# A change to a kernel

A Trainium2 kernel in raw Bass. Each change is traced through the code before it is run; then its result is given, and at the end why.

## The inputs

From the reference program:

~~~python
kernel_name = 'mk_adaln_ffn_d1_seqx_r8_26a2a9'
~~~

The reference program's inputs, by name, type and shape:

~~~text
x: float32 [32, 32, 256]
itok_B_0_7: int32 [32]
L0_cond_Wg: float32 [256, 1024]
L0_cond_Wu: float32 [256, 1024]
L0_cond_Wd: float32 [1024, 256]
L0_cond_Ag: float32 [8, 256, 16]
L0_cond_Bg: float32 [8, 16, 1024]
L0_cond_Au: float32 [8, 256, 16]
L0_cond_Bu: float32 [8, 16, 1024]
L0_cond_Ad: float32 [8, 1024, 16]
L0_cond_Bd: float32 [8, 16, 256]
L0_ffn_ln_w: float32 [256]
L0_ffn_ff_ln_w: float32 [256]
L0_ffn_wq: float32 [256, 2048]
L0_ffn_wk: float32 [256, 512]
L0_ffn_wv: float32 [256, 512]
L0_ffn_wo: float32 [2048, 256]
L0_ffn_wg: float32 [256, 16]
L0_ffn_w1: float32 [16, 256, 256]
L0_ffn_w3: float32 [16, 256, 256]
L0_ffn_w2: float32 [16, 256, 256]
~~~

## The kernel

This version passes the check below. Parts that the changes do not touch are left out, as marked.

~~~python
from contextlib import ExitStack
import numpy as np
import concourse.bass as bass
from concourse import mybir
ALU = mybir.AluOpType
ACT = mybir.ActivationFunctionType
F32 = mybir.dt.float32
F32R = mybir.dt.float32r
I32 = mybir.dt.int32
U32 = mybir.dt.uint32
AX = mybir.AxisListType
P = 128
SEQ = 32
D = 256
KD = D // P
T = 1024
NT = T // P
SPT = P // SEQ
GROUP = 512
NG = T // GROUP
TPG = GROUP // P
X_STEP, XA_STEP, ROWS_STEP = 2, 4, 12
ROUTE = (0, NT - 2, NT)
ROUTE_STEPS = 10
HID = 1024
MH = HID // P
NAD = 8
RANK = 16
HEADS, KVH, HD = 32, 8, 64
QPK = HEADS // KVH
KVP = KVH // 2
QKC = (HEADS + KVH) * HD // GROUP
NE, TOPK = 16, 4
EPS = 1e-5
SCALE = 1.0 / 8.0
WG, WU, BG, BU, WD, AD, MCOLS = 0, 256, 512, 640, 768, 1024, 1152
AG, AU, BD, HCOLS = 0, 256, 512, 768
QCHUNKS = (HEADS + 2 * KVH) * HD // GROUP
OCHUNKS = 4
ECOLS = 3 * KD * D
C_COS, C_SIN, C_MASK, C_LN, C_FF, C_EXP, C_EPS, CCOLS = 0, 64, 128, 384, 386, 388, 389, 390
def build(nc, x, seq_adapter, cond_head, cond_w, qkv_w, wo_w, gate_w, expert_w, norms, consts, out):
    with ExitStack() as ctx:
        cursor = [nc.sbuf_base + 31 & ~31]
        def sb(name, shape, dt=F32):
            size = 4 * int(np.prod(shape[1:]))
            t = nc.alloc_sbuf_tensor_at(name, shape, dt, offset=cursor[0])
# ... lines 48 to 50 left out
        def pair(name, shape):
            return sb(name + "_hi", shape, F32R), sb(name + "_lo", shape, F32R)
        def sem(name):
            return ctx.enter_context(nc.semaphore(name))
        def ps(name, shape):
            return ctx.enter_context(nc.psum_tensor(name, shape, F32))
# ... lines 57 to 108 left out
        after = cursor[0]
# ... lines 110 to 118 left out
        ew_hi, ew_lo = pair("ew", [P, 2, ECOLS])
        ew_raw = sb("ew_raw", [P, 2, ECOLS])
# ... lines 121 to 140 left out
        w_dram = nc.dram_tensor("moe_weights", (NE, NT, P), F32, kind="Internal").ap()
# ... lines 142 to 152 left out
        NCH = 1 + MH + QCHUNKS + OCHUNKS + 1
# ... lines 154 to 185 left out
        route_step, top_exp = sem("route_step"), sem("top_exp")
        eidx_done, eidx_f_done = sem("eidx_done"), sem("eidx_f_done")
        wT_full, wT_done, w_out = sem("wT_full"), sem("wT_done"), sem("w_out")
        seed_done = sem("seed_done")
        ew_raw_in = [sem(f"ew_raw_in{i}") for i in range(2)]
        ew_lo_done = sem("ew_lo_done")
        ew_hi_in = [sem(f"ew_hi_in{i}") for i in range(2)]
        wbc_in = [sem(f"wbc_in{i}") for i in range(2)]
        x_again = sem("x_again")
        m_full, m_silu, m_gated, m_act = sem("m_full"), sem("m_silu"), sem("m_gated"), sem("m_act")
        m_hi, m_lo, m_used = sem("m_hi"), sem("m_lo"), sem("m_used")
        acc_full = sem("acc_full")
        out_rows, out_done = sem("out_rows"), sem("out_done")
        x_dram = x.rearrange("b s d -> (b s) d").rearrange("(t p) d -> p t d", p=P)
        out_dram = out.rearrange("b s d -> (b s) d").rearrange("(t p) d -> p t d", p=P)
        chunks = [(cond_head, head_hi[:, :], head_lo[:, :])]
        chunks += [(cond_w[:, m, :], cw_hi[:, m, :], cw_lo[:, m, :]) for m in range(MH)]
        FIRST_QKV = len(chunks)
        chunks += [(qkv_w[:, c, :], qkvw_hi[:, c, :, :].rearrange("p k n -> p (k n)"),
                    qkvw_lo[:, c, :, :].rearrange("p k n -> p (k n)")) for c in range(QCHUNKS)]
        FIRST_WO = len(chunks)
# ... lines 207 to 214 left out
        def wait(eng, semaphore, value):
            if isinstance(value, int) and value <= 0:
                return
            eng.wait_ge(semaphore, value)
        def xT_bank(g, k):
            return gu[0][k] if g == 0 else wide[:, 3, :]
        def xa_bank(g, i):
            return gu[1][i] if g == 0 else wide[:, 3, :]
        def attn_bank(t):
            return wide[:, 3, D:2 * D] if isinstance(t, int) and t == 0 else ringT[:, 1, D:2 * D]
        def kl_bank(moe):
            return wide[:, 3 - (moe - (NT - 2)), :] if isinstance(moe, int) and moe >= NT - 2 else ringT[:, 1, :]
        def turned(c, part, qT):
            if c > 0:
                return [(qT[:, c - 1, :, :].rearrange("p s (g q) -> p g s q", g=QPK),
# ... lines 230 to 233 left out
        def o_turned(a, oT):
            return (oT[:, a * QPK:(a + 1) * QPK, :].rearrange("p g (s q) -> p g s q", s=SPT),
                    ringT[:, a % 2, :].rearrange("p (s g q) -> p g s q", s=SPT, g=QPK))
        def lo_part(lo, full, hi):
            return dict(out=lo, in0=full, in1=hi.bitcast(F32), op=ALU.subtract)
        block = ctx.enter_context(nc.Block())
        @block.sync
        def _(sp):
            def raw(n, src, cols):
                wait(sp, lo_done, n - 1)
                sp.dma_start(staging[:, n % 2, 0:cols], src).then_inc(raw_in[n % 2], 16)
            sp.dma_start(x_rows[:, :, :], x_dram[:, 0:TPG, :]).then_inc(x_in, 16)
            raw(0, chunks[0][0], chunks[0][1].shape[-1])
            raw(1, chunks[1][0], chunks[1][1].shape[-1])
            sp.dma_start(seq_ids[:, :], seq_adapter.partition_broadcast(P)).then_inc(ids_in, 16)
            sp.dma_start(cst[:, 0:C_LN], consts).then_inc(cst_in, 16)
            sp.dma_start(cst[:, C_LN:C_EXP], norms).then_inc(cst_in, 16)
            for n in range(2, FIRST_WO + 2):
                raw(n, chunks[n][0], chunks[n][1].shape[-1])
                if n == 3:
                    sp.wait_ge(xT_full, KD)
                    sp.dma_start(x_rows[:, :, :], x_dram[:, TPG:NT, :]).then_inc(x_in, 16)
            def spread_v(t):
                sp.wait_ge(v_lo_done, t + 1)
                wait(sp, o_full, t)
                for src, dst in ((v_hi, v_blk_hi), (v_lo, v_blk_lo)):
                    for q in range(SPT):
                        row = slice(q * SEQ, (q + 1) * SEQ)
                        sp.dma_start(dst[row, :, q, :].bitcast(F32), src[row, :].bitcast(F32).rearrange("p (h d) -> p h d", d=HD)).then_inc(v_spread, 16)
            sp.wait_ge(blocks_zero, 2)
            spread_v(0)
            for n in range(FIRST_WO + 2, NCH):
                raw(n, chunks[n][0], chunks[n][1].shape[-1])
            with sp.Fori(1, NT) as t:
                spread_v(t)
            sp.wait_ge(v_full, NT)
            for b in range(2):
                sp.dma_start(ew_raw[:, b, :], expert_w[b, :, :]).then_inc(ew_raw_in[b], 16)
            sp.wait_ge(wT_done, 1)
            sp.dma_start(w_dram.rearrange("e t p -> t e p"), wT[:, :]).then_inc(w_out, 16)
            sp.wait_ge(w_out, 16)
            for b in range(2):
                sp.dma_start(wbc[:, b, :], w_dram[b, :, :].rearrange("t p -> (t p)").partition_broadcast(P)
                             ).then_inc(wbc_in[b], 16)
            sp.dma_start(x_fin[:, :, :], x_dram).then_inc(x_again, 16)
            with sp.Fori(1, NE // 2) as i:
                for b in range(2):
                    e = i * 2 + b
                    sp.wait_ge(ew_lo_done, e - 1)
                    sp.dma_start(ew_raw[:, b, :], expert_w[bass.ds(e, 1), :, :].rearrange("o p n -> (o p) n")
                                 ).then_inc(ew_raw_in[b], 16)
                    sp.wait_ge(m_gated, (e - 1) * 4)
                    sp.dma_start(wbc[:, b, :], w_dram[bass.ds(e, 1), :, :].rearrange("o t p -> (o t p)").partition_broadcast(P)
                                 ).then_inc(wbc_in[b], 16)
            for h in range(4):
                sp.wait_ge(out_rows, h + 1)
                sp.dma_start(out_dram[:, 2 * h:2 * h + 2, :], resid[:, 2 * h:2 * h + 2, :]).then_inc(out_done, 16)
            sp.wait_ge(out_done, 16 * 4)
        @block.gpsimd
        def _(pool):
            def load_hi(n):
                pool.dma_start(chunks[n][1], chunks[n][0]).then_inc(hi_in[n], 16)
            for n in range(FIRST_QKV):
                load_hi(n)
                if n == 0:
                    pool.memset(ident[:, :], 0.0).then_inc(ident_zero, 1)
                    pool.iota(eidx[:, :], pattern=[[1, NE]], base=0, channel_multiplier=0).then_inc(eidx_done, 1)
                    pool.iota(part_id[:, :], pattern=[[0, 1]], base=0, channel_multiplier=1).then_inc(mask_step, 1)
                    pool.memset(cst[:, C_EXP:C_EXP + 1], -0.5).then_inc(powers_set, 1)
# ... lines 303 to 306 left out
            def split(n):
                _src, hi, lo = chunks[n]
                pool.wait_ge(raw_in[n % 2], 16 * (n // 2 + 1))
                pool.wait_ge(hi_in[n], 16)
                pool.wait_ge(lo_done, n)
                pool.tensor_tensor(**lo_part(lo, staging[:, n % 2, 0:hi.shape[-1]], hi)).then_inc(lo_done, 1)
            for n in range(2, FIRST_WO):
                split(n)
                if n - 2 + FIRST_QKV < FIRST_WO:
                    load_hi(n - 2 + FIRST_QKV)
            load_hi(NCH - 1)
            def row_scales(g):
                cols = slice(g * TPG, (g + 1) * TPG)
                pool.wait_ge(meansq1_done, TPG * (g + 1))
                pool.tensor_scalar(shifted1[:, cols], meansq1[:, cols], EPS, None, ALU.add).then_inc(shifted1_done, 1)
                pool.wait_ge(shifted1_done, g + 1)
                pool.tensor_tensor(rstd1[:, cols], shifted1[:, cols],
                                   cst[:, C_EXP:C_EXP + 1].broadcast_to([P, TPG]), ALU.pow).then_inc(rstd1_done, 1)
# ... lines 325 to 331 left out
            def rope_add(t, c):
                pool.wait_ge(qk_read, QKC * t + c + 1)
                wait(pool, qkT_full, QKC * t)
                cos = qc[:, c % 2, :].rearrange("p (h f d) -> p h f d", f=2, d=HD // 2)
                sin = qs[:, c % 2, :].rearrange("p (h f d) -> p h f d", f=2, d=HD // 2)
# ... lines 337 to 345 left out
            def moe_rows(t):
                pool.wait_ge(meansq2_done, t + 1)
                pool.tensor_tensor(shifted2[:, :], meansq2[:, :], cst[:, C_EPS:C_EPS + 1], ALU.add).then_inc(shifted2_done, 1)
                pool.wait_ge(shifted2_done, t + 1)
                pool.tensor_tensor(rstd2[:, :], shifted2[:, :], cst[:, C_EXP:C_EXP + 1], ALU.pow).then_inc(rstd2_done, 1)
                pool.wait_ge(rstd2_done, t + 1)
                if not (isinstance(t, int) and t == 0):
                    pool.wait_ge(kl_full, t + 4)
                pool.tensor_tensor(hrow[:, 0, :], resid[:, t, :], rstd2[:, 0:1].broadcast_to([P, D]),
                                   ALU.mult).then_inc(h2_ready, 1)
# ... lines 356 to 368 left out
            pool.wait_ge(rstd1_done, NG)
            def attend(t, moe=True, rows=True, attn=True):
                if rows:
                    attention_rows(t + 2)
                if moe:
                    moe_rows(t - 2)
                shift(t)
                if attn:
                    for c in range(QKC):
                        rope_add(t + 1, c)
# ... lines 379 to 381 left out
            attend(1, moe=False)
            attend(2)
            with pool.Fori(3, NT - 2) as t:
                attend(t)
            attend(NT - 2, rows=False)
            attend(NT - 1, rows=False, attn=False)
            def expert_load(e, b, first=False):
                if not first:
                    pool.wait_ge(m_used, 4 * (e - 1))
                pool.dma_start(ew_hi[:, b, :], expert_w[bass.ds(e, 1), :, :].rearrange("o p n -> (o p) n")
                               ).then_inc(ew_hi_in[b], 16)
            def expert_lo(e, b, i):
                pool.wait_ge(ew_hi_in[b], 16 * (i + 1))
                pool.wait_ge(ew_raw_in[b], 16 * (i + 1))
                pool.tensor_tensor(**lo_part(ew_lo[:, b, :], ew_raw[:, b, :], ew_hi[:, b, :])).then_inc(ew_lo_done, 1)
            def experts(i, first=False, last=False):
                for b in range(2):
                    e = i * 2 + b
                    if not (last and b == 1) and not (first and b == 0):
                        expert_load(e + 1, 1 - b)
                        expert_lo(e + 1, 1 - b, i + b)
            pool.wait_ge(v_full, NT)
            expert_load(0, 0, True)
            expert_lo(0, 0, 0)
            moe_rows(NT - 2)
            expert_load(1, 1, True)
            expert_lo(1, 1, 0)
            moe_rows(NT - 1)
            experts(0, first=True)
            with pool.Fori(1, NE // 2 - 1) as i:
                experts(i)
            experts(NE // 2 - 1, last=True)
        @block.scalar
        def _(act_e):
            def copy(out, in_, scale=None):
                if scale is None:
                    return act_e.activation(out, in_, ACT.Copy)
                return act_e.activation(out, in_, ACT.Copy, scale=scale)
            def x_hi(g, k):
                act_e.wait_ge(xT_full, KD * g + k + 1)
                copy(xT[g][0][:, k, :], xT_bank(g, k)).then_inc(xT_hi_done, 1)
            def xa_hi(g, i):
                act_e.wait_ge(xa_masked, 2 * g + i + 1)
                copy(xa_parts[g][0][:, i, :], xa[:, i, :]).then_inc(xa_hi_done, 1)
            def down_a_hi(g):
                act_e.wait_ge(da_masked, g + 1)
                copy(da_hi[:, :], xa[:, 1, :]).then_inc(da_hi_done, 1)
# ... lines 429 to 443 left out
            def kl_hi(moe, attn):
                if moe is not None:
                    for k in range(KD):
                        last = copy(h2T_hi[:, k, bass.ds(moe * P, P)], kl_bank(moe)[:, k * P:(k + 1) * P],
                                    cst[:, C_FF + k:C_FF + k + 1])
                    last.then_inc(h2T_hi_done, 1)
                if attn is not None:
                    for k in range(KD):
                        last = copy(hT_hi[:, k, :], attn_bank(attn)[:, k * P:(k + 1) * P],
                                    cst[:, C_LN + k:C_LN + k + 1])
                    last.then_inc(hT_hi_done, 1)
# ... lines 455 to 459 left out
            def residual_square(t):
                act_e.wait_ge(x1_done, t + 1)
                wait(act_e, shifted2_done, t)
                act_e.wait_ge(meansq1_done, NT) if isinstance(t, int) and t == 0 else wait(act_e, meansq2_done, t)
                act_e.activation(hrow[:, 0, :], resid[:, t, :], ACT.Square, scale=D ** -0.5,
                                 accum_out=meansq2[:, :]).then_inc(meansq2_done, 1)
            def turned_hi(t):
                for c in range(QKC):
                    act_e.wait_ge(qkT_full, QKC * t + c + 1)
                    for dst, src in turned(c, 0, qT_hi):
                        last = copy(dst, src)
                    last.then_inc(qkT_hi_done, 1)
            def outputs_hi(t, a):
                act_e.wait_ge(oT_full, KVP * t + a + 1)
                copy(*o_turned(a, oT_hi)).then_inc(oT_hi_done, 1)
            def attend(t, before=True, attn=True, moe=True, rows=True):
                if moe:
                    residual_square(t - 2)
                if before:
                    outputs_hi(t - 1, 0)
                    outputs_hi(t - 1, 1)
                act_e.wait_ge(z_shifted, t + 1)
                zv = z[:, :, :, :].rearrange("p a n k -> p (a n k)")
                act_e.activation(zv, zv, ACT.Exp).then_inc(prob_done, 1)
                if before:
                    outputs_hi(t - 1, 2)
                    outputs_hi(t - 1, 3)
                for j in range(2):
                    act_e.wait_ge(pT_full, 2 * t + j + 1)
                    copy(pT_hi[:, j * 4:(j + 1) * 4, :].rearrange("p a n -> p (a n)"), ringT[:, j, :]).then_inc(pT_hi_done, 1)
                if attn:
                    v_part(t + 1)
                    turned_hi(t + 1)
                if rows or moe:
                    act_e.wait_ge(kl_full, t + 3)
                    kl_hi(t - 2 if moe else None, t + 2 if rows else None)
            for k in range(KD):
                x_hi(0, k)
            for i in range(2):
                xa_hi(0, i)
            for s in range(MH * NG):
                hidden(s)
                if X_STEP <= s < X_STEP + KD:
# ... lines 503 to 523 left out
            attend(2)
            with act_e.Fori(3, NT - 2) as t:
                attend(t)
            attend(NT - 2, rows=False)
            attend(NT - 1, attn=False, rows=False)
            residual_square(NT - 2)
            for a in range(KVP):
                outputs_hi(NT - 1, a)
            act_e.wait_ge(kl_full, NT + 3)
            kl_hi(NT - 2, None)
            def route_exp(g):
                ts = slice(ROUTE[g], ROUTE[g + 1])
                act_e.wait_ge(route_step, ROUTE_STEPS * g + 2)
                act_e.activation(tope[:, ts, :].rearrange("p t k -> p (t k)"), gate[:, ts, :].rearrange("p t k -> p (t k)"),
                                 ACT.Exp).then_inc(top_exp, 1)
# ... lines 539 to 545 left out
            def experts(i):
                for b in range(2):
                    for s in range(4):
                        step = i * 8 + (4 * b + s)
                        act_e.wait_ge(m_full, step + 1)
                        wait(act_e, m_gated, step - 1)
                        act_e.activation(msilu[:, s % 2, :], gu[1 - s % 2][0], ACT.Silu).then_inc(m_silu, 1)
                        act_e.wait_ge(m_act, step + 1)
                        wait(act_e, m_used, step - 1)
                        copy(mact_hi[:, s % 2, :], mact[:, s % 2, :]).then_inc(m_hi, 1)
            experts(0)
# ... lines 557 to 559 left out
        def _(dve):
            def first_split(n):
                _src, hi, lo = chunks[n]
                dve.wait_ge(raw_in[n], 16)
                dve.wait_ge(hi_in[n], 16)
                dve.tensor_tensor(**lo_part(lo, staging[:, n, 0:hi.shape[-1]], hi)).then_inc(lo_done, 1)
            def x_low(g, k):
                dve.wait_ge(xT_hi_done, KD * g + (KD if g == 0 else k + 1))
                dve.tensor_tensor(**lo_part(xT[g][1][:, k, :], xT_bank(g, k), xT[g][0][:, k, :])).then_inc(xT_lo_done, 1)
            first_split(0)
            for k in range(KD):
# ... lines 571 to 589 left out
            def xa_mask(g, i):
                dve.wait_ge(xa_full, 2 * g + i + 1)
                masked(xa[:, i, :], g, xa_bank(g, i)).then_inc(xa_masked, 1)
            def xa_low(g, i):
                dve.wait_ge(xa_hi_done, 2 * g + i + 1)
                dve.tensor_tensor(**lo_part(xa_parts[g][1][:, i, :], xa[:, i, :], xa_parts[g][0][:, i, :])).then_inc(xa_lo_done, 1)
            def down_a(g):
                dve.wait_ge(act_used, MH * (g + 1))
                wait(dve, meansq1_done, TPG * g)
                masked(xa[:, 1, :], g, wide[:, 2, :]).then_inc(da_masked, 1)
                dve.wait_ge(da_hi_done, g + 1)
                dve.tensor_tensor(**lo_part(da_lo[:, :], xa[:, 1, :], da_hi[:, :])).then_inc(da_lo_done, 1)
            def hidden(s):
                dve.wait_ge(silu_done, s + 1)
# ... lines 604 to 621 left out
            def rope_products(t, c):
                dve.wait_ge(qk_full, QKC * t + c + 1)
                wait(dve, qk_roped, QKC * t + c - 1)
                heads = GROUP // HD
                src = ringA[:, c % 2, :].rearrange("p (h d) -> p h d", d=HD)
                for dst, col in ((qc, C_COS), (qs, C_SIN)):
                    table = cst[:, col:col + HD].unsqueeze(1).broadcast_to([P, heads, HD])
                    last = dve.tensor_tensor(dst[:, c % 2, :].rearrange("p (h d) -> p h d", d=HD), src, table, ALU.mult)
                last.then_inc(qk_read, 1)
            def v_low(t):
                dve.wait_ge(v_hi_done, t + 1)
                dve.tensor_tensor(**lo_part(v_lo[:, :], ringA[:, 1, :], v_hi[:, :])).then_inc(v_lo_done, 1)
            def residual(t):
                dve.wait_ge(y_full, t + 1)
                dve.tensor_tensor(resid[:, t, :], ringA[:, 0, 0:D], resid[:, t, :], ALU.add).then_inc(x1_done, 1)
# ... lines 637 to 659 left out
            def turned_low(t):
                for c in range(QKC):
                    dve.wait_ge(qkT_hi_done, QKC * t + c + 1)
                    for (hi, src), (lo, _src) in zip(turned(c, 0, qT_hi), turned(c, 1, qT_lo)):
                        last = dve.tensor_tensor(**lo_part(lo, src, hi))
                    last.then_inc(qkT_lo_done, 1)
            def rows_low(moe, attn):
                if moe is not None:
                    dve.wait_ge(h2T_hi_done, moe + 1)
                if attn is not None:
                    dve.wait_ge(hT_hi_done, attn + 1)
                kl_lo(moe, attn)
            def outputs_low(t, a):
                dve.wait_ge(oT_hi_done, KVP * t + a + 1)
                dve.tensor_tensor(**lo_part(o_turned(a, oT_lo)[0], o_turned(a, oT_hi)[1], o_turned(a, oT_hi)[0])
                                  ).then_inc(oT_lo_done, 1)
            def probs_low(t, j):
                dve.wait_ge(pT_hi_done, 2 * t + j + 1)
                half = slice(j * 4, (j + 1) * 4)
                dve.tensor_tensor(**lo_part(pT_lo[:, half, :].rearrange("p a n -> p (a n)"), ringT[:, j, :],
                                            pT_hi[:, half, :].rearrange("p a n -> p (a n)"))).then_inc(pT_lo_done, 1)
            def mask_scores(t):
# ... lines 682 to 692 left out
                dve.tensor_reduce(zmax[:, :], z[:, :, :, :].rearrange("p a n k -> p (a n) k"), AX.X, ALU.max).then_inc(zmax_done, 1)
            def sums(t):
                dve.wait_ge(prob_done, t + 1)
                dve.tensor_reduce(zsum[:, :], z[:, :, :, :].rearrange("p a n k -> p (a n) k"), AX.X, ALU.add).then_inc(zsum_done, 1)
                dve.wait_ge(zsum_done, t + 1)
                dve.reciprocal(zinv[:, :, :, :].rearrange("p a j s -> p (a j s)"), zsum[:, :]).then_inc(zinv_done, 1)
            def norm(t):
                dve.wait_ge(o_full, t + 1)
                dve.wait_ge(zinv_done, t + 1)
                for a in range(KVP):
                    inv = zinv[:, a, :, :].unsqueeze(3).broadcast_to([P, 2, SPT, HD])
                    dve.tensor_tensor(o_rows[:, :, a, :].rearrange("p s (j d) -> p j s d", j=2),
                                      wide[:, a, :].rearrange("p (j s d) -> p j s d", j=2, s=SPT), inv, ALU.mult).then_inc(o_normed, 1)
            def attend(t, before=True, attn=True, moe=True, rows=True):
                mask_scores(t)
                if attn:
                    rope_products(t + 1, 0)
                if before:
                    outputs_low(t - 1, 0)
                    outputs_low(t - 1, 1)
                if attn:
                    rope_products(t + 1, 1)
                if before:
                    outputs_low(t - 1, 2)
                if attn:
                    rope_products(t + 1, 2)
                if before:
                    outputs_low(t - 1, 3)
                sums(t)
                probs_low(t, 0)
                probs_low(t, 1)
                if attn:
                    rope_products(t + 1, 3)
                    rope_products(t + 1, 4)
                norm(t)
                if attn:
                    v_low(t + 1)
                    turned_low(t + 1)
                if rows or moe:
                    rows_low(t - 2 if moe else None, t + 2 if rows else None)
                if before:
                    residual(t - 1)
            v_low(0)
            turned_low(0)
            rows_low(None, 1)
            attend(0, before=False, moe=False)
            attend(1, moe=False)
            attend(2)
            with dve.Fori(3, NT - 2) as t:
                attend(t)
            attend(NT - 2, rows=False)
            attend(NT - 1, attn=False, rows=False)
            for a in range(KVP):
                outputs_low(NT - 1, a)
            def route(g):
                ts, n = slice(ROUTE[g], ROUTE[g + 1]), ROUTE[g + 1] - ROUTE[g]
                done = ROUTE_STEPS * g
                dve.wait_ge(logit_full, g + 1)
                dve.tensor_copy(logit[:, ts, :].rearrange("p t e -> p (t e)"), ringA[:, 1, ROUTE[g] * NE:ROUTE[g + 1] * NE]
                                ).then_inc(logit_done, 1)
# ... lines 753 to 766 left out
                dve.tensor_tensor(hits, topi_f[:, ts, :].rearrange("p t k -> p (t k)").unsqueeze(2).broadcast_to([P, n * TOPK, NE]),
                                  eidx_f[:, :].unsqueeze(1).broadcast_to([P, n * TOPK, NE]), ALU.is_equal).then_inc(route_step, 1)
                dve.wait_ge(top_exp, g + 1)
                dve.tensor_reduce(gsum[:, ts], tope[:, ts, :], AX.X, ALU.add).then_inc(route_step, 1)
# ... lines 771 to 776 left out
                dve.tensor_tensor(hits, hits, gate[:, ts, :].rearrange("p t k -> p (t k)").unsqueeze(2).broadcast_to(
                    [P, n * TOPK, NE]), ALU.mult).then_inc(route_step, 1)
                dve.wait_ge(route_step, done + 9)
                dve.tensor_reduce(wtok[:, ts, :], hit[:, ts, :, :].rearrange("p t k e -> p t e k"), AX.X, ALU.add).then_inc(route_step, 1)
# ... lines 781 to 786 left out
            def experts(i):
                for b in range(2):
                    for s in range(4):
                        step = i * 8 + (4 * b + s)
                        dve.wait_ge(m_silu, step + 1)
                        if s == 0:
                            dve.wait_ge(wbc_in[b], (i + 1) * 16)
                        n = s // 2
                        dve.tensor_tensor(mgated[:, s % 2, :], msilu[:, s % 2, :], wbc[:, b, n * GROUP:(n + 1) * GROUP],
                                          ALU.mult).then_inc(m_gated, 1)
                        dve.wait_ge(m_gated, step + 1)
                        dve.tensor_tensor(mact[:, s % 2, :], mgated[:, s % 2, :], gu[1 - s % 2][1], ALU.mult).then_inc(m_act, 1)
                        dve.wait_ge(m_hi, step + 1)
                        dve.tensor_tensor(**lo_part(mact_lo[:, s % 2, :], mact[:, s % 2, :], mact_hi[:, s % 2, :])).then_inc(m_lo, 1)
            experts(0)
            with dve.Fori(1, NE // 2) as i:
                experts(i)
            dve.wait_ge(x_again, 16)
            dve.wait_ge(acc_full, 1)
            for h in range(4):
                dve.tensor_tensor(resid[:, 2 * h:2 * h + 2, :].rearrange("p t d -> p (t d)"), wide[:, h, :],
                                  x_fin[:, 2 * h:2 * h + 2, :].rearrange("p t d -> p (t d)"), ALU.add).then_inc(out_rows, 1)
        @block.tensor
        def _(pe):
            def product(out, st, mv, first, last):
                terms = ((st[0], mv[0]), (st[0], mv[1]), (st[1], mv[0]))
                for i, (a, b) in enumerate(terms):
                    mm = pe.matmul(out, a, b, start=first and i == 0, stop=last and i == 2, skip_group_check=True)
                return mm
# ... lines 816 to 868 left out
            def rows_turned(moe, attn):
                if moe is not None:
                    pe.wait_ge(h2_ready, moe + 1)
                    for k in range(KD):
                        mm = pe.transpose(kl_bank(moe)[:, k * P:(k + 1) * P], hrow[:, 0, k * P:(k + 1) * P], ident[:, :])
                if attn is not None:
                    pe.wait_ge(h_ready, attn + 1)
                    for k in range(KD):
                        mm = pe.transpose(attn_bank(attn)[:, k * P:(k + 1) * P], hrow[:, 1, k * P:(k + 1) * P], ident[:, :])
                mm.then_inc(kl_full, 1)
            def project(t, c):
                if isinstance(t, int) and t == 0:
                    pe.wait_ge(lo_done, FIRST_QKV + c + 1)
                if c == 0:
                    pe.wait_ge(hT_lo_done, t + 1)
                    wait(pe, x1_done, t - 2)
                    if isinstance(t, int) and t == 0:
                        pe.wait_ge(act_done, MH * NG - 1)
                elif c == 1:
                    wait(pe, v_lo_done, t)
                else:
                    pe.wait_ge(qk_read, QKC * t + c - 1)
                for k in range(KD):
                    mm = product(ringA[:, c % 2, :], (hT_hi[:, k, :], hT_lo[:, k, :]),
                                 (qkvw_hi[:, c, k, :], qkvw_lo[:, c, k, :]), k == 0, k == KD - 1)
                mm.then_inc(qk_full if c < QKC else v_full, 1)
            def turn_qk(t, c):
                pe.wait_ge(qk_roped, QKC * t + c + 1)
                if isinstance(t, int) and t == 0 and c == 0:
                    pe.wait_ge(act_done, MH * NG)
                if c < 2:
                    wait(pe, pT_lo_done, 2 * (t - 1) + c + 1)
                else:
                    pe.wait_ge(qkT_lo_done, QKC * t + c - 1)
                for n in range(GROUP // P):
                    mm = pe.transpose(ringT[:, c % 2, n * P:(n + 1) * P], qr[:, c, n * P:(n + 1) * P], ident[:, :])
                mm.then_inc(qkT_full, 1)
            def scores(t):
                if isinstance(t, int) and t == 0:
                    pe.wait_ge(meansq1_done, NT)
                wait(pe, o_normed, KVP * t)
                for a in range(KVP):
                    pe.wait_ge(qkT_lo_done, QKC * t + a + 2)
                    bank = wide[:, a, :].rearrange("p (x s k) -> p x s k", x=4, s=SPT)
                    for s in range(SPT):
# ... lines 914 to 916 left out
                mm.then_inc(s_full, 1)
            def turn_p(t, j, before):
                if j == 0:
                    pe.wait_ge(prob_done, t + 1)
                if before:
                    pe.wait_ge(oT_lo_done, KVP * (t - 1) + 3 + j)
                elif j == 0:
                    pe.wait_ge(qkT_lo_done, QKC)
                else:
                    pe.wait_ge(hT_lo_done, 2)
                for a in range(KVP):
                    n = j * 4 + a
                    rows = z[:, n // 2, (n % 2) * SPT:(n % 2 + 1) * SPT, :].rearrange("p s k -> p (s k)")
                    mm = pe.transpose(ringT[:, j, a * P:(a + 1) * P], rows, ident[:, :])
                mm.then_inc(pT_full, 1)
            def heads_out(t):
                pe.wait_ge(v_lo_done, t + 1)
                pe.wait_ge(v_spread, 16 * 2 * SPT * (t + 1))
                for h in range(KVH):
                    if h % 4 == 0:
                        pe.wait_ge(pT_lo_done, 2 * t + h // 4 + 1)
                    v_ = [blk[:, h, :, :].rearrange("p s d -> p (s d)") for blk in (v_blk_hi, v_blk_lo)]
                    mm = product(wide[:, h // 2, (h % 2) * D:(h % 2 + 1) * D], (pT_hi[:, h, :], pT_lo[:, h, :]), v_, True, True)
                mm.then_inc(o_full, 1)
            def turn_o(t, a):
                pe.wait_ge(o_normed, KVP * t + a + 1)
                if a < 2 and isinstance(t, int) and t == NT - 1:
                    pe.wait_ge(*((pT_lo_done, 2 * NT) if a == 0 else (h2T_lo_done, NT - 2)))
                elif a == 0:
                    pe.wait_ge(qkT_lo_done, QKC * (t + 2))
                elif a == 1:
                    if not isinstance(t, int) or t + 2 < NT:
                        pe.wait_ge(hT_lo_done, t + 3)
                    if isinstance(t, int):
                        wait(pe, h2T_lo_done, t - 1)
                else:
                    pe.wait_ge(oT_lo_done, KVP * t + a - 1)
                for s in range(SPT):
                    mm = pe.transpose(ringT[:, a % 2, s * P:(s + 1) * P], o_rows[:, s, a, :], ident[:, :])
                mm.then_inc(oT_full, 1)
            def attention_out(t, part, attn=True):
                if part == 0:
                    pe.wait_ge(oT_lo_done, KVP * (t + 1))
                    if isinstance(t, int) and t == 0:
                        pe.wait_ge(lo_done, FIRST_WO + OCHUNKS)
                    if attn:
                        pe.wait_ge(qk_read, QKC * (t + 3))
                    else:
                        pe.wait_ge(x1_done, t)
                for n in range(part * QPK, (part + 1) * QPK):
                    mm = product(ringA[:, 0, 0:D], (oT_hi[:, n, :], oT_lo[:, n, :]), (wo_hi[:, n, :], wo_lo[:, n, :]),
                                 n == 0, n == KVP * QPK - 1)
                if part == KVP - 1:
                    mm.then_inc(y_full, 1)
            pe.wait_ge(ident_done, 1)
            for k in range(KD):
                turn_x(0, k)
            for i in range(2):
                x_adapters(0, i)
# ... lines 976 to 999 left out
            rows_turned(None, 1)
            def logits(tiles, last=False):
                for t in tiles:
                    pe.wait_ge(h2T_lo_done, t + 1)
                    for k in range(KD):
                        tok = slice(t * P, (t + 1) * P)
                        mm = product(ringA[:, 1, t * NE:(t + 1) * NE], (h2T_hi[:, k, tok], h2T_lo[:, k, tok]),
                                     (wg_hi[:, k, :], wg_lo[:, k, :]), k == 0, k == KD - 1)
                if last:
                    mm.then_inc(logit_full, 1)
            def attend(t, before=True, attn=True, moe=True, rows=True):
                scores(t)
                if attn:
                    project(t + 1, 0)
                if before:
                    turn_o(t - 1, 0)
                    turn_o(t - 1, 1)
                if attn:
                    project(t + 1, 1)
                if before:
                    turn_o(t - 1, 2)
                if attn:
                    project(t + 1, 2)
                if before:
                    turn_o(t - 1, 3)
                if attn:
                    project(t + 1, 3)
                else:
                    pe.wait_ge(lo_done, NCH)
                    pe.wait_ge(v_lo_done, NT)
                    logits(range(NT - 3))
                turn_p(t, 0, before)
                turn_p(t, 1, before)
                if attn:
                    project(t + 1, 4)
                heads_out(t)
                if attn:
                    project(t + 1, QKC)
                for c in range(QKC):
                    if before and c < KVP - 1:
                        attention_out(t - 1, c, attn)
                    if attn:
                        turn_qk(t + 1, c)
                if attn:
                    pe.wait_ge(qkT_lo_done, QKC * (t + 1) + 4)
                elif moe:
                    pe.wait_ge(pT_lo_done, 2 * (t + 1))
                if rows or moe:
                    rows_turned(t - 2 if moe else None, t + 2 if rows else None)
                if before:
                    attention_out(t - 1, KVP - 1, attn)
            attend(0, before=False, moe=False)
            attend(1, moe=False)
            attend(2)
            with pe.Fori(3, NT - 2) as t:
                attend(t)
            attend(NT - 2, rows=False)
            attend(NT - 1, attn=False, rows=False)
            def gate_up_e(e, b, n, j):
                step = e * 4 + (2 * n + j)
                if n == 0 and j == 0:
                    pe.wait_ge(ew_lo_done, e + 1)
                wait(pe, m_act, step - 1)
                if isinstance(e, int) and step == 1:
                    pe.wait_ge(logit_done, 2)
                for i in range(2):
                    for k in range(KD):
                        c = (i * KD + k) * D + j * P
                        tok = slice(n * GROUP, (n + 1) * GROUP)
                        mm = product(gu[1 - j][i], (ew_hi[:, b, c:c + P], ew_lo[:, b, c:c + P]),
                                     (h2T_hi[:, k, tok], h2T_lo[:, k, tok]), k == 0, k == KD - 1)
                mm.then_inc(m_full, 1)
            def down_e(e, b, n, j, last=False):
                pe.wait_ge(m_lo, e * 4 + (2 * n + j + 1))
                c = (2 * KD + j) * D
                for i in range(TPG):
                    tile = n * TPG + i
                    tok = slice(i * P, (i + 1) * P)
                    mm = product(wide[:, tile // 2, (tile % 2) * D:(tile % 2 + 1) * D], (mact_hi[:, j, tok], mact_lo[:, j, tok]),
                                 (ew_hi[:, b, c:c + D], ew_lo[:, b, c:c + D]), False, last)
                mm.then_inc(m_used, 1)
            def seed(tiles):
                for tile in tiles:
                    pe.matmul(wide[:, tile // 2, (tile % 2) * D:(tile % 2 + 1) * D], ident[:, :], resid[:, tile, :],
                              start=tile % 2 == 0, stop=False, skip_group_check=True)
            STEPS = [(b, n, j) for b in range(2) for n in range(2) for j in range(2)]
            turn_o(NT - 1, 0)
            turn_o(NT - 1, 1)
            logits([NT - 3], True)
            turn_o(NT - 1, 2)
            turn_o(NT - 1, 3)
            pe.wait_ge(x1_done, 4)
            seed(range(4))
            rows_turned(NT - 2, None)
            for a in range(KVP):
                attention_out(NT - 1, a, False)
            pe.wait_ge(logit_done, 1)
            logits([NT - 2])
            gate_up_e(0, 0, 0, 0)
            rows_turned(NT - 1, None)
            logits([NT - 1], True)
            pe.wait_ge(x1_done, NT)
# ... lines 1102 to 1106 left out
            seed(range(NT - 2, NT))
            def experts(i, last=False):
                for s, (b, n, j) in enumerate(STEPS):
                    if s + 2 < len(STEPS):
                        b2, n2, j2 = STEPS[s + 2]
                        gate_up_e(i * 2 + b2, b2, n2, j2)
                    elif not last:
                        gate_up_e(i * 2 + 2, *STEPS[s + 2 - len(STEPS)])
                    down_e(i * 2 + b, b, n, j, last and b == 1)
            experts(0)
            with pe.Fori(1, NE // 2 - 1) as i:
                experts(i)
            experts(NE // 2 - 1, last=True)
            pe.wait_ge(m_used, 4 * NE)
            pe.nop().then_inc(acc_full, 1)
_INPUTS = ["x", "seq_adapter", "cond_head", "cond_w", "qkv_w", "wo_w", "gate_w", "expert_w", "norms", "consts"]
def lay_out(inputs):
    def ktiles(w):
        return w.reshape(-1, P, w.shape[-1]).transpose(1, 0, 2)
    i = {k: np.asarray(v) for k, v in inputs.items()}
    def adapters(w):
        return w.transpose(1, 0, 2).reshape(w.shape[1], NAD * RANK)
# ... lines 1129 to 1132 left out
    def hid(w):
        return w.reshape(P, KD, MH, P).transpose(0, 2, 1, 3).reshape(P, MH, KD * P)
# ... lines 1135 to 1147 left out
    rope = np.tile(np.concatenate([cos, cos, sin, -sin], 1), (SPT, 1))
    pos = np.arange(P) % SEQ
    mask = np.tile(np.where(np.arange(SEQ)[None, :] <= pos[:, None], 0.0, -1e30), (1, 2 * SPT)).astype(np.float32)
# ... lines 1151 to 1154 left out
def kernel(**inputs):
# ... lines 1156 to 1159 left out
    args = [nc.dram_tensor(f"in_{n}", laid[n].shape, mybir.dt.from_np(laid[n].dtype), kind="ExternalInput").ap() for n in _INPUTS]
    out = nc.dram_tensor("out_0", inputs["x"].shape, F32, kind="ExternalOutput").ap()
# ... lines 1162 to 1165 left out
~~~

## The check

Each version is built for the chip and then run in the instruction-level simulator with its race detector on. The run must end, and the outputs must be finite and agree with the reference within bounds. A version can fail by a data race, a semaphore race, a deadlock, NaN or inf, wrong values, a read of memory that it has not written, or a refusal by the build. The simulator fills memory that was never written with NaN and refuses most reads of bytes that still belong to an earlier tile.

## Change 1, to the kernel above

~~~diff
--- before.py
+++ after.py
@@ -37,7 +37,9 @@
 AG, AU, BD, HCOLS = 0, 256, 512, 768
 QCHUNKS = (HEADS + 2 * KVH) * HD // GROUP
 OCHUNKS = 4
+OPARTS = KVP * QPK // 2
 ECOLS = 3 * KD * D
+EPARTS = (slice(0, 2 * KD * D), slice(2 * KD * D, ECOLS))
 C_COS, C_SIN, C_MASK, C_LN, C_FF, C_EXP, C_EPS, CCOLS = 0, 64, 128, 384, 386, 388, 389, 390
 def build(nc, x, seq_adapter, cond_head, cond_w, qkv_w, wo_w, gate_w, expert_w, norms, consts, out):
     with ExitStack() as ctx:
@@ -189,12 +191,11 @@
         seed_done = sem("seed_done")
         ew_raw_in = [sem(f"ew_raw_in{i}") for i in range(2)]
         ew_lo_done = sem("ew_lo_done")
-        ew_hi_in = [sem(f"ew_hi_in{i}") for i in range(2)]
+        ew_hi_in = [[sem(f"ew_hi_in{i}_{part}") for part in range(2)] for i in range(2)]
         wbc_in = [sem(f"wbc_in{i}") for i in range(2)]
         x_again = sem("x_again")
         m_full, m_silu, m_gated, m_act = sem("m_full"), sem("m_silu"), sem("m_gated"), sem("m_act")
         m_hi, m_lo, m_used = sem("m_hi"), sem("m_lo"), sem("m_used")
-        acc_full = sem("acc_full")
         out_rows, out_done = sem("out_rows"), sem("out_done")
         x_dram = x.rearrange("b s d -> (b s) d").rearrange("(t p) d -> p t d", p=P)
         out_dram = out.rearrange("b s d -> (b s) d").rearrange("(t p) d -> p t d", p=P)
@@ -279,7 +280,7 @@
             with sp.Fori(1, NE // 2) as i:
                 for b in range(2):
                     e = i * 2 + b
-                    sp.wait_ge(ew_lo_done, e - 1)
+                    sp.wait_ge(ew_lo_done, 2 * (e - 1))
                     sp.dma_start(ew_raw[:, b, :], expert_w[bass.ds(e, 1), :, :].rearrange("o p n -> (o p) n")
                                  ).then_inc(ew_raw_in[b], 16)
                     sp.wait_ge(m_gated, (e - 1) * 4)
@@ -293,7 +294,7 @@
         def _(pool):
             def load_hi(n):
                 pool.dma_start(chunks[n][1], chunks[n][0]).then_inc(hi_in[n], 16)
-            for n in range(FIRST_QKV):
+            for n in range(4):
                 load_hi(n)
                 if n == 0:
                     pool.memset(ident[:, :], 0.0).then_inc(ident_zero, 1)
@@ -312,8 +313,8 @@
                 pool.tensor_tensor(**lo_part(lo, staging[:, n % 2, 0:hi.shape[-1]], hi)).then_inc(lo_done, 1)
             for n in range(2, FIRST_WO):
                 split(n)
-                if n - 2 + FIRST_QKV < FIRST_WO:
-                    load_hi(n - 2 + FIRST_QKV)
+                if n + 2 < FIRST_WO:
+                    load_hi(n + 2)
             load_hi(NCH - 1)
             def row_scales(g):
                 cols = slice(g * TPG, (g + 1) * TPG)
@@ -385,27 +386,34 @@
                 attend(t)
             attend(NT - 2, rows=False)
             attend(NT - 1, rows=False, attn=False)
-            def expert_load(e, b, first=False):
+            def expert_load(part, e, b, first=False):
                 if not first:
-                    pool.wait_ge(m_used, 4 * (e - 1))
-                pool.dma_start(ew_hi[:, b, :], expert_w[bass.ds(e, 1), :, :].rearrange("o p n -> (o p) n")
-                               ).then_inc(ew_hi_in[b], 16)
-            def expert_lo(e, b, i):
-                pool.wait_ge(ew_hi_in[b], 16 * (i + 1))
+                    pool.wait_ge(*((m_full, 4 * (e - 1)) if part == 0 else (m_used, 4 * (e - 1))))
+                cols = EPARTS[part]
+                pool.dma_start(ew_hi[:, b, cols], expert_w[bass.ds(e, 1), :, cols].rearrange("o p n -> (o p) n")
+                               ).then_inc(ew_hi_in[b][part], 16)
+            def expert_lo(part, b, i):
+                cols = EPARTS[part]
+                pool.wait_ge(ew_hi_in[b][part], 16 * (i + 1))
                 pool.wait_ge(ew_raw_in[b], 16 * (i + 1))
-                pool.tensor_tensor(**lo_part(ew_lo[:, b, :], ew_raw[:, b, :], ew_hi[:, b, :])).then_inc(ew_lo_done, 1)
+                pool.tensor_tensor(**lo_part(ew_lo[:, b, cols], ew_raw[:, b, cols], ew_hi[:, b, cols])).then_inc(ew_lo_done, 1)
             def experts(i, first=False, last=False):
                 for b in range(2):
                     e = i * 2 + b
                     if not (last and b == 1) and not (first and b == 0):
-                        expert_load(e + 1, 1 - b)
-                        expert_lo(e + 1, 1 - b, i + b)
+                        for part in range(2):
+                            expert_load(part, e + 1, 1 - b)
+                            expert_lo(part, 1 - b, i + b)
             pool.wait_ge(v_full, NT)
-            expert_load(0, 0, True)
-            expert_lo(0, 0, 0)
+            for part in range(2):
+                expert_load(part, 0, 0, True)
+            for part in range(2):
+                expert_lo(part, 0, 0)
             moe_rows(NT - 2)
-            expert_load(1, 1, True)
-            expert_lo(1, 1, 0)
+            for part in range(2):
+                expert_load(part, 1, 1, True)
+            for part in range(2):
+                expert_lo(part, 1, 0)
             moe_rows(NT - 1)
             experts(0, first=True)
             with pool.Fori(1, NE // 2 - 1) as i:
@@ -476,14 +484,11 @@
                 if moe:
                     residual_square(t - 2)
                 if before:
-                    outputs_hi(t - 1, 0)
-                    outputs_hi(t - 1, 1)
+                    outputs_hi(t - 1, 2)
+                    outputs_hi(t - 1, 3)
                 act_e.wait_ge(z_shifted, t + 1)
                 zv = z[:, :, :, :].rearrange("p a n k -> p (a n k)")
                 act_e.activation(zv, zv, ACT.Exp).then_inc(prob_done, 1)
-                if before:
-                    outputs_hi(t - 1, 2)
-                    outputs_hi(t - 1, 3)
                 for j in range(2):
                     act_e.wait_ge(pT_full, 2 * t + j + 1)
                     copy(pT_hi[:, j * 4:(j + 1) * 4, :].rearrange("p a n -> p (a n)"), ringT[:, j, :]).then_inc(pT_hi_done, 1)
@@ -493,6 +498,8 @@
                 if rows or moe:
                     act_e.wait_ge(kl_full, t + 3)
                     kl_hi(t - 2 if moe else None, t + 2 if rows else None)
+                outputs_hi(t, 0)
+                outputs_hi(t, 1)
             for k in range(KD):
                 x_hi(0, k)
             for i in range(2):
@@ -527,8 +534,8 @@
             attend(NT - 2, rows=False)
             attend(NT - 1, attn=False, rows=False)
             residual_square(NT - 2)
-            for a in range(KVP):
-                outputs_hi(NT - 1, a)
+            outputs_hi(NT - 1, 2)
+            outputs_hi(NT - 1, 3)
             act_e.wait_ge(kl_full, NT + 3)
             kl_hi(NT - 2, None)
             def route_exp(g):
@@ -708,21 +715,17 @@
                 if attn:
                     rope_products(t + 1, 0)
                 if before:
-                    outputs_low(t - 1, 0)
-                    outputs_low(t - 1, 1)
+                    outputs_low(t - 1, 2)
+                    outputs_low(t - 1, 3)
                 if attn:
                     rope_products(t + 1, 1)
-                if before:
-                    outputs_low(t - 1, 2)
-                if attn:
                     rope_products(t + 1, 2)
-                if before:
-                    outputs_low(t - 1, 3)
-                sums(t)
                 probs_low(t, 0)
                 probs_low(t, 1)
                 if attn:
                     rope_products(t + 1, 3)
+                sums(t)
+                if attn:
                     rope_products(t + 1, 4)
                 norm(t)
                 if attn:
@@ -730,8 +733,10 @@
                     turned_low(t + 1)
                 if rows or moe:
                     rows_low(t - 2 if moe else None, t + 2 if rows else None)
+                outputs_low(t, 0)
                 if before:
                     residual(t - 1)
+                outputs_low(t, 1)
             v_low(0)
             turned_low(0)
             rows_low(None, 1)
@@ -742,8 +747,8 @@
                 attend(t)
             attend(NT - 2, rows=False)
             attend(NT - 1, attn=False, rows=False)
-            for a in range(KVP):
-                outputs_low(NT - 1, a)
+            outputs_low(NT - 1, 2)
+            outputs_low(NT - 1, 3)
             def route(g):
                 ts, n = slice(ROUTE[g], ROUTE[g + 1]), ROUTE[g + 1] - ROUTE[g]
                 done = ROUTE_STEPS * g
@@ -802,8 +807,8 @@
             with dve.Fori(1, NE // 2) as i:
                 experts(i)
             dve.wait_ge(x_again, 16)
-            dve.wait_ge(acc_full, 1)
             for h in range(4):
+                dve.wait_ge(m_used, 4 * NE - (2 if h < 2 else 0))
                 dve.tensor_tensor(resid[:, 2 * h:2 * h + 2, :].rearrange("p t d -> p (t d)"), wide[:, h, :],
                                   x_fin[:, 2 * h:2 * h + 2, :].rearrange("p t d -> p (t d)"), ALU.add).then_inc(out_rows, 1)
         @block.tensor
@@ -963,10 +968,10 @@
                         pe.wait_ge(qk_read, QKC * (t + 3))
                     else:
                         pe.wait_ge(x1_done, t)
-                for n in range(part * QPK, (part + 1) * QPK):
+                for n in range(2 * part, 2 * part + 2):
                     mm = product(ringA[:, 0, 0:D], (oT_hi[:, n, :], oT_lo[:, n, :]), (wo_hi[:, n, :], wo_lo[:, n, :]),
                                  n == 0, n == KVP * QPK - 1)
-                if part == KVP - 1:
+                if part == OPARTS - 1:
                     mm.then_inc(y_full, 1)
             pe.wait_ge(ident_done, 1)
             for k in range(KD):
@@ -1012,18 +1017,11 @@
                 if attn:
                     project(t + 1, 0)
                 if before:
-                    turn_o(t - 1, 0)
-                    turn_o(t - 1, 1)
+                    turn_o(t - 1, 2)
+                    turn_o(t - 1, 3)
                 if attn:
                     project(t + 1, 1)
-                if before:
-                    turn_o(t - 1, 2)
-                if attn:
                     project(t + 1, 2)
-                if before:
-                    turn_o(t - 1, 3)
-                if attn:
-                    project(t + 1, 3)
                 else:
                     pe.wait_ge(lo_done, NCH)
                     pe.wait_ge(v_lo_done, NT)
@@ -1031,15 +1029,18 @@
                 turn_p(t, 0, before)
                 turn_p(t, 1, before)
                 if attn:
+                    project(t + 1, 3)
                     project(t + 1, 4)
                 heads_out(t)
                 if attn:
                     project(t + 1, QKC)
                 for c in range(QKC):
-                    if before and c < KVP - 1:
+                    if before:
                         attention_out(t - 1, c, attn)
                     if attn:
                         turn_qk(t + 1, c)
+                if before:
+                    attention_out(t - 1, QKC, attn)
                 if attn:
                     pe.wait_ge(qkT_lo_done, QKC * (t + 1) + 4)
                 elif moe:
@@ -1047,7 +1048,11 @@
                 if rows or moe:
                     rows_turned(t - 2 if moe else None, t + 2 if rows else None)
                 if before:
-                    attention_out(t - 1, KVP - 1, attn)
+                    attention_out(t - 1, QKC + 1, attn)
+                turn_o(t, 0)
+                if before:
+                    attention_out(t - 1, QKC + 2, attn)
+                turn_o(t, 1)
             attend(0, before=False, moe=False)
             attend(1, moe=False)
             attend(2)
@@ -1058,7 +1063,7 @@
             def gate_up_e(e, b, n, j):
                 step = e * 4 + (2 * n + j)
                 if n == 0 and j == 0:
-                    pe.wait_ge(ew_lo_done, e + 1)
+                    pe.wait_ge(ew_lo_done, 2 * e + 1)
                 wait(pe, m_act, step - 1)
                 if isinstance(e, int) and step == 1:
                     pe.wait_ge(logit_done, 2)
@@ -1071,6 +1076,8 @@
                 mm.then_inc(m_full, 1)
             def down_e(e, b, n, j, last=False):
                 pe.wait_ge(m_lo, e * 4 + (2 * n + j + 1))
+                if n == 0 and j == 0:
+                    pe.wait_ge(ew_lo_done, 2 * e + 2)
                 c = (2 * KD + j) * D
                 for i in range(TPG):
                     tile = n * TPG + i
@@ -1083,16 +1090,14 @@
                     pe.matmul(wide[:, tile // 2, (tile % 2) * D:(tile % 2 + 1) * D], ident[:, :], resid[:, tile, :],
                               start=tile % 2 == 0, stop=False, skip_group_check=True)
             STEPS = [(b, n, j) for b in range(2) for n in range(2) for j in range(2)]
-            turn_o(NT - 1, 0)
-            turn_o(NT - 1, 1)
             logits([NT - 3], True)
             turn_o(NT - 1, 2)
             turn_o(NT - 1, 3)
             pe.wait_ge(x1_done, 4)
             seed(range(4))
             rows_turned(NT - 2, None)
-            for a in range(KVP):
-                attention_out(NT - 1, a, False)
+            for part in range(OPARTS):
+                attention_out(NT - 1, part, False)
             pe.wait_ge(logit_done, 1)
             logits([NT - 2])
             gate_up_e(0, 0, 0, 0)
@@ -1117,8 +1122,6 @@
             with pe.Fori(1, NE // 2 - 1) as i:
                 experts(i)
             experts(NE // 2 - 1, last=True)
-            pe.wait_ge(m_used, 4 * NE)
-            pe.nop().then_inc(acc_full, 1)
 _INPUTS = ["x", "seq_adapter", "cond_head", "cond_w", "qkv_w", "wo_w", "gate_w", "expert_w", "norms", "consts"]
 def lay_out(inputs):
     def ktiles(w):
~~~

### Trace

1. Diff hunk by hunk.
- Constants: OPARTS = 4*4//2 = 8; EPARTS = columns 0:1024 and 1024:1536 of ECOLS = 1536.
- Semaphores: `ew_hi_in` becomes 2x2; `acc_full` goes.
- sync: the `ew_raw` reload waits `ew_lo_done` 2*(e-1).
- gpsimd start: `load_hi` for n = 0..3, then `load_hi(n + 2)` after each split.
- gpsimd experts: loads and subtractions of ew_hi/ew_lo by part; part 0 waits `m_full`, part 1 `m_used`.
- scalar, vector, tensor: turns 0 and 1 of oT move to the end of attend(t); turns 2 and 3 stay in attend(t+1). `sums` moves after `rope_products(t + 1, 3)`; project 3 moves after turn_p.
- attention_out: 8 parts of two n each, ringA bank 0.
- gate_up_e waits 2e+1, down_e waits 2e+2. The final vector adds wait `m_used` 62 or 64.

2. Chunk loads. FIRST_QKV = 9, QCHUNKS = 48*64/512 = 6, FIRST_WO = 15, NCH = 20. Loads 0..3 come first; n = 2..12 add 4..14. Each of 0..14 is loaded once. split(2) needs hi_in[2], already issued; split(4) needs the load issued after split(2). Split 14 needs the load issued after split(12). `load_hi` itself waits on nothing, so nothing circular appears. Lines 303 to 306 are left out, as is the code that loads and splits chunks 15 to 18; no verdict rests on them.

3. Are all 16 n of oT multiplied once? QKC = 40*64/512 = 5. The loop gives parts 0..4, then QKC = 5, 6, and 7. `range(2 * part, 2 * part + 2)` covers 0..15; start falls at n = 0, stop at n = 15, and `part == OPARTS - 1` raises y_full. Between them PE writes only ringT and, with rows_turned, ringT[:,1]. The bank holding the group, ringA[:,0], gets no other `start`. The tail loop over OPARTS does the same for tile 7.

4. May oT_hi of tile t be overwritten while attention_out(t-1) reads it? turn_o(t,0) follows parts 0..6; the copy it releases writes n = 0..3, read by parts 0 and 1. Part 7 then reads n = 14, 15. turn_o(t,1) releases n = 4..7, parts 2 and 3. Turns 2 and 3 come in attend(t+1), after part 7. The tensor engine page of the Trainium skill says matmuls start and complete in program order, so oT_full implies those reads ended. The vector engine's old reads of oT_hi ended before `pe.wait_ge(oT_lo_done, KVP * (t + 1))` at part 0. No overlap is left.

5. ringT bank 0 at turn_o(t,0): the last user is turn_qk(t+1,4), and the wait is `qkT_lo_done` 5*(t+2), all five turns. For t = 0 that is 10. For t = 7, no turn_qk exists and the wait is `pT_lo_done` 16, the last turn_p. Turns 2 of tile t-1 wait `oT_lo_done` 4(t-1)+1; turn_p(t,0) waits 4(t-1)+3, turn_p(t,1) 4(t-1)+4. In all cases the previous user of the bank is named.

6. ringT bank 1 at turn_o(t,1): rows_turned(t-2, t+2) has just filled it. Waits: t = 0, hT_lo_done 3; t = 2, hT 5 and h2T 1; t = 4 in the loop, hT 7 only; t = 6, h2T 5; t = 7, h2T 6. With a register t, is the h2T read closed? Formerly project(t+2,0) waited x1_done t before it, which stood after rows_low in the vector stream. That extra ordering no longer precedes turn_o. kl_lo is left out, so whether hT_lo_done is its last increment is not seen; the matching kl_hi does moe first and attn last. Printed lines show no failure, and this stays a residual doubt.

7. Deadlock, middle trip t = 4.
- PE: scores(4), project(5,0), turn_o(3,2), turn_o(3,3), project(5,1), project(5,2), turn_p, project(5,3), project(5,4), heads_out(4).
- Vector: mask, rope 0, outputs_low(3,2), (3,3), rope 1, rope 2, probs 0 and 1, rope 3, sums, rope 4, norm.
- turn_o(3,2) wants oT_lo_done 13 and turn_o(3,3) wants 14, both given at the end of vector attend(3).
- project(5,3) wants qk_read 27, meaning ropes 0 and 1; project(5,4) wants 28, rope 2. Both precede probs_low, which waits only on turn_p and the scalar copies.
- Scalar does outputs_hi(3,2), (3,3), then Exp, which matches turn_p following both turns.
- attention_out(3,0) wants qk_read 30: rope 4 stands before norm. No cycle.

8. End of the same trip. PE: rows_turned, part 6, turn_o(4,0), part 7, turn_o(4,1). Vector: rows_low, outputs_low(4,0), residual(3), outputs_low(4,1). outputs_low(4,0) waits for the scalar copy of turn 0; residual(3) waits y_full 4 from part 7. turn_o(4,1) needs rows_low, done earlier. Scalar: kl_hi, outputs_hi(4,0), (4,1). These agree.

9. First and last trips. attend(0): before=False, turn_o(0,0) and (0,1) run, and all three engines do outputs for a = 0, 1; attend(1) handles 2 and 3. The scalar calls for 0 and 1 are left out. attend(7): attn=False; PE takes the else branch with logits(range(5)); attention_out(6,0) wants x1_done 6, from attend(6). Tail: outputs 2 and 3 of tile 7 on all engines, oT_lo_done reaches 32, as attention_out(7,0) asks. seed and rows_turned(6) write wide after turn_o(7,3) waited o_normed 32, so norm has read those banks.

10. sums later: z's bytes are overwritten by v_part(t+1), v_low(t+1) and mask_scores(t+1), all behind a wait for `zsum_done` t+1 on their engine; norm waits `zinv_done` t+1, still raised earlier. heads_out overwrites wide, whose scores mask_scores has consumed; its pT_lo_done waits imply that. o_rows of tile t is rewritten by norm(t+1), which waits o_full t+2, after turns 2 and 3.

11. Expert halves. gate_up columns (i*2+k)*256 + j*128 + 128 end at 1024; down columns start at 1024. Reload of part 0 for e waits m_full 4(e-1): every gate_up of e-2 is complete. Part 1 waits m_used 4(e-1): every down of e-2. ew_lo halves are written after the same waits in the pool stream. Counts: e = 2 waits ew_hi_in[0][part] 32, second load; e = 3 waits 32 on buffer 1; e = 15 waits 128, the eighth. Each half has its own semaphore, so no increment stands in for another.

12. ew_lo_done goes e part 0 → 2e+1, part 1 → 2e+2. PE order: gate_up(e+1,0,0) precedes down(e,1,0). Part 0 of e+1 needs m_full 4e and the pool past part 1 of e, which needs m_used 4(e-1); all of those are issued earlier. The sync reload at e = 2 waits 2, expert 0 in both halves. Neither stream blocks the other.

13. Final adds. m_used 62 means steps 60 and 61 of expert 15 (n = 0) ended; their tiles 0..3 lie in wide 0 and 1. Steps 62 and 63 write wide 2 and 3. h = 0, 1 read banks 0, 1; h = 2, 3 wait for 64. No bank is read while written. The increments sit on the matmuls, as the PSUM page wants; removing the nop loses nothing. resid's readers on PE come earlier in order.

14. Legality: operands keep their engines and dtypes, only with narrower columns; semaphores grow by one net.

15. The forecast is a pass. The riskiest access is turn_o(t,1) into ringT bank 1 right after rows_turned, closed by `pe.wait_ge(hT_lo_done, t + 3)` as far as the printed lines show; oT_hi reuse is closed by PE order.

Verdict before the run: it passes the check (chance of passing: 86 in 100).

### Result

The version passed the check.

## Why change 1 passed

A near version failed with a semaphore race:

~~~text
SemaphoreRace: Pool (I-606) waits for semaphore $204 ew_hi_in0 >= 16, which can be met by Pool (I-603) (incremented it to 16) and also by Pool (I-604) (incremented it to 32): on hardware the wait may pass after either.
~~~

From that version to this one:

~~~diff
--- before.py
+++ after.py
@@ -192,5 +192,5 @@
         ew_raw_in = [sem(f"ew_raw_in{i}") for i in range(2)]
         ew_lo_done = sem("ew_lo_done")
-        ew_hi_in = [sem(f"ew_hi_in{i}") for i in range(2)]
+        ew_hi_in = [[sem(f"ew_hi_in{i}_{part}") for part in range(2)] for i in range(2)]
         wbc_in = [sem(f"wbc_in{i}") for i in range(2)]
         x_again = sem("x_again")
@@ -392,8 +392,8 @@
                 cols = EPARTS[part]
                 pool.dma_start(ew_hi[:, b, cols], expert_w[bass.ds(e, 1), :, cols].rearrange("o p n -> (o p) n")
-                               ).then_inc(ew_hi_in[b], 16)
+                               ).then_inc(ew_hi_in[b][part], 16)
             def expert_lo(part, b, i):
                 cols = EPARTS[part]
-                pool.wait_ge(ew_hi_in[b], 16 * (2 * i + part + 1))
+                pool.wait_ge(ew_hi_in[b][part], 16 * (i + 1))
                 pool.wait_ge(ew_raw_in[b], 16 * (i + 1))
                 pool.tensor_tensor(**lo_part(ew_lo[:, b, cols], ew_raw[:, b, cols], ew_hi[:, b, cols])).then_inc(ew_lo_done, 1)
~~~

Expert 0 is where this could break. The code issues `expert_load(part, 0, 0, True)` for both parts back to back, then calls `expert_lo(part, 0, 0)`, so two DMAs into `ew_hi[:, 0, ...]` are in flight together. Part 0 must not be subtracted until columns 0:1024 have landed.

`pool.wait_ge(ew_hi_in[b][part], 16 * (i + 1))` keeps this right. Each half has its own semaphore, so 16 on `ew_hi_in[0][0]` can come only from the part 0 load.

The near version counted both halves on `ew_hi_in[b]` and waited `16 * (2 * i + part + 1)`, which is 16 for i = 0, part 0. Its message names that wait, I-606, as one that I-603 can meet and also I-604. The rule comes from the message, and the Trainium skill's DMA page agrees: with two DMAs in flight on one semaphore, early engine completions of the later one can fill the count before the earlier has landed. The near version's effect on a chip was not run.

Expert 1 is loaded in the same back-to-back way. The later experts load and subtract one part before the next. Reuse of the buffers is held by `m_full` for the gate and up columns and by `m_used` for the down columns.

The trace in hindsight. The forecast was right. Step 11 decided it: "Each half has its own semaphore, so no increment stands in for another" is the property that the near version lacks. It did not spell out that expert 0 issues both loads before the first wait. Its counts recount correctly: 32 for e = 2 and e = 3, 128 for e = 15.

Step 6 left open whether `hT_lo_done` alone covers the h2T read at `turn_o(t, 1)` for a register t. That rests on the left-out `kl_lo`, and step 15 leans on the same wait. The run reported no race there, which settles it for the checker only. Steps 2 and 9 also mark left-out lines; the run completed without a fault from them.

To carry over. When one DMA load is split into parts issued back to back, check that each part's wait uses a semaphore that no other in-flight part increments, unless the wait counts that increment too, or the increment is ordered after the wait or after the increments it counts; a running count on a shared semaphore that leaves out an unordered part does not tell which part has landed.
